# A change to a kernel

A Trainium2 kernel in raw Bass. Each change is traced through the code before it is run; then its result is given, and at the end why.

## The inputs

From the reference program:

~~~python
kernel_name = 'mk_prb_d1_jaxref_r4_306c30'
_drawn_inputs = setup_inputs
def setup_inputs(seed: int=0):
    np.random.seed(seed)
    _w = jnp.asarray
    def _L0_attn_setup():
        import jax, jax.numpy as jnp
        import numpy as np
        import math
        NH, NKV, D = (32, 8, 128)
        def _alibi_slopes(n):
            cp2 = 2 ** math.floor(math.log2(n))
            base = 2.0 ** (-8.0 / cp2)
            slopes = base ** np.arange(1, cp2 + 1, dtype=np.float32)
            if cp2 != n:
                extra_base = 2.0 ** (-4.0 / cp2)
                extra = extra_base ** np.arange(1, 1 + 2 * (n - cp2), 2, dtype=np.float32)
                slopes = np.concatenate([slopes, extra])
            return slopes.astype(np.float32)
        key = jax.random.key(seed)
        k1, k2, k3 = jax.random.split(key, 3)
        B, S, H = (4, 256, 1024)
        qkv_out = NH * D + 2 * NKV * D
        return {'hidden_states': jax.random.normal(k1, (B, S, H), jnp.float32) * 0.02, 'w_qkv': jax.random.normal(k2, (H, qkv_out), jnp.float32) * 0.02, 'w_o': jax.random.normal(k3, (NH * D, H), jnp.float32) * 0.02}
    _L0_attn_in = _L0_attn_setup()
    def _L0_ffn_setup():
        import jax, jax.numpy as jnp
        import numpy as np
        RANKS = (8, 16, 32, 64)
        TOPK = 1
        SCALING = 1.0 / 4
        key = jax.random.key(seed)
        ks = jax.random.split(key, 7)
        D_IN, D_OUT, MAX_R, N_RANKS = (1024, 1024, 64, len(RANKS))
        B_, S_ = (4, 512)
        return {'hidden_states': jax.random.normal(ks[0], (B_, S_, D_IN), jnp.float32), 'W': jax.random.normal(ks[1], (D_OUT, D_IN), jnp.float32) * 0.02, 'b': jax.random.normal(ks[2], (D_OUT,), jnp.float32) * 0.02, 'A': jax.random.normal(ks[3], (MAX_R, D_IN), jnp.float32) * 0.02, 'B': jnp.zeros((D_OUT, MAX_R), jnp.float32) + jax.random.normal(ks[4], (D_OUT, MAX_R), jnp.float32) * 0.02, 'gate_w': jax.random.normal(ks[5], (N_RANKS, D_IN), jnp.float32) * 0.02, 'gate_b': jax.random.normal(ks[6], (N_RANKS,), jnp.float32) * 0.02}
    _L0_ffn_in = _L0_ffn_setup()
    _d = {'L0_attn_hidden_states': _L0_attn_in['hidden_states'], 'L0_attn_w_qkv': _L0_attn_in['w_qkv'], 'L0_attn_w_o': _L0_attn_in['w_o'], 'L0_ffn_W': _L0_ffn_in['W'], 'L0_ffn_b': _L0_ffn_in['b'], 'L0_ffn_A': _L0_ffn_in['A'], 'L0_ffn_B': _L0_ffn_in['B'], 'L0_ffn_gate_w': _L0_ffn_in['gate_w'], 'L0_ffn_gate_b': _L0_ffn_in['gate_b']}
    _x0 = _d['L0_attn_hidden_states']
    _d['L0_attn_hidden_states'] = jax.random.normal(jax.random.fold_in(jax.random.key(seed), 1), (4, 512, 1024), dtype=_x0.dtype)
    del _x0
    return _d
def setup_inputs(seed=0):
    import zlib
    import numpy as np
    out = dict(_drawn_inputs(seed))
    spreads = {}
    factors = {'L0_ffn_b': 3.562, 'L0_ffn_gate_b': 25.518}
    for name, (base, spread) in spreads.items():
        noise = np.random.default_rng([zlib.crc32(name.encode()), seed]).standard_normal(out[name].shape)
        drawn = base * np.exp(spread * noise) if base else spread * noise
        out[name] = jnp.asarray(drawn.astype(out[name].dtype))
    for name, factor in factors.items():
        out[name] = (out[name] * factor).astype(out[name].dtype)
    return out
~~~

## The kernel

This version passes the check below. Parts that the changes do not touch are left out, as marked.

~~~python
from contextlib import ExitStack
import numpy as np
import concourse.bass as bass
from concourse import mybir
ALU = mybir.AluOpType
ACT = mybir.ActivationFunctionType
AX = mybir.AxisListType
F32 = mybir.dt.float32
F32R = mybir.dt.float32r
P = 128
HIDDEN = 1024
HEADS = 32
KV_HEADS = 8
G = HEADS // KV_HEADS
D = 128
BATCH = 4
SEQ = 512
TOKENS = BATCH * SEQ
SCALE = float(D) ** -0.5
EPS = 1e-5
RANKS = (8, 16, 32, 64)
R = max(RANKS)
E = len(RANKS)
MASKED = 1e36
AG = R + E
LK = R + 1
PAIRS = BATCH // 2
TT = 8
KT = 4
QT = SEQ // P
NP = QT * (QT + 1) // 2 * P
OFF = [P * (i * (i + 1) // 2) for i in range(QT)]
TOFF = {0: 0, 1: 512, 3: 896, 2: 1024}
MATRICES = 7
VALUES, KEYS, FFN, Q0, Q1, Q2, Q3 = range(MATRICES)
QUERIES = {Q0: 0, Q1: 1, Q2: 2, Q3: 3}
STEPS = 7
STARTS = (0, 1, 3)
LAST = Q3
TOTAL = PAIRS * MATRICES * STEPS
UNITS = BATCH * HEADS
EARLY = 6
SETS = UNITS // G
PARTS = 2 * STEPS
SHARES = (range(0, 4), range(4, 7), range(7, 11), range(11, 14))
OUT_SUMS = ((0, 3), (0, 2), (0, 6), (0, 4), (1, 3), (1, 2), (1, 6), (1, 4))
SUM_SHARES = (range(0, 3), range(3, 4), range(4, 7), range(7, 8))
GROUPS = KV_HEADS
GROUP_UNITS = SETS // GROUPS * G
CHUNK = 128
CHUNKS = 8 * KV_HEADS
STEP_CHUNKS = (0, 1, 1, 2, 2, 1, 1)
LAST_CHUNKS = (1, 1, 1, 2, 2, 1, 0)
WO_ORDER = (0, 1, 6, 4, 3, 5, 2)
WO_HALVES = (slice(0, 3), slice(3, 7))
WO_PLACES = 11
ACC_PLACES = 3
def block_program(nc, x, w_all, w_o, w_ag, w_lora, gate_b, consts, out):
    with ExitStack() as ctx:
        base = 16512
        def at(name, offset, shape, dt=F32):
            return nc.alloc_sbuf_tensor_at(name, shape, dt, offset=base + offset)
        def sem(name):
            return ctx.enter_context(nc.semaphore(name))
        K = 1024
        x_hi = at("x_hi", 0, [P, STEPS, KT, SEQ], F32R)
        x_lo = at("x_lo", 56 * K, [P, STEPS, KT, SEQ], F32R)
        x_raw = at("x_raw", 56 * K, [P, STEPS, KT, SEQ])
        w_hi = at("w_hi", 112 * K, [P, 3, 1024], F32R)
        w_lo = at("w_lo", 124 * K, [P, 3, 1024], F32R)
        raw = [at(f"raw{i}", (136 + 8 * i) * K, [P, KT * 512]) for i in range(4)]
        res_a = at("res_a", 168 * K, [P, 4, 512])
        res_b = at("res_b", 176 * K, [P, 4, 512])
        res_hi = at("res_hi", 184 * K, [P, 4, 512], F32R)
        lora_hi = at("lora_hi", 184 * K, [P, HIDDEN], F32R)
        lora_lo = at("lora_lo", 188 * K, [P, HIDDEN], F32R)
        lora_raw = at("lora_raw", 176 * K, [P, HIDDEN])
        rows = at("rows", 16 * K, [P, TT, HIDDEN])
        ag_raw = at("ag_raw", 192 * K, [P, 8 * AG])
        ag_hi = at("ag_hi", 192 * K + 2176, [P, 8 * AG], F32R)
        ag_lo = at("ag_lo", 192 * K + 4352, [P, 8 * AG], F32R)
        ag_rows = at("ag_rows", 192 * K + 6528, [P, 1024])
        ag_out = at("ag_out", 192 * K + 10624, [P, TT, AG])
        u_mask = at("u_mask", 192 * K, [P, TT, R])
        u_hi = at("u_hi", 192 * K + 2176, [P, 1024], F32R)
        u_lo = at("u_lo", 192 * K + 6528, [P, 1024], F32R)
        d_hi = at("d_hi", 192 * K, [P, 512], F32R)
        d_lo = at("d_lo", 192 * K + 10624, [P, 512], F32R)
        wp_raw = [at(f"wp_raw{i}", (192 + 2 * i) * K, [P, 4, CHUNK]) for i in range(2)]
        wp = [at("wp_blocks", 196 * K, [P, 3, 2, CHUNK], F32R), at("wp_sums", 199 * K, [P, 4, 2, CHUNK], F32R)]
        rest = 192 * K + 12800
        ident = at("ident", rest, [P, P])
        stats = at("stats", rest + 512, [P, 2, 2, 6])
        moments = at("moments", rest + 640, [P, TT, 2])
        rstd = at("rstd", rest + 704, [P, TT])
        root = at("root", rest + 736, [P, TT])
        newton = at("newton", rest + 768, [P, TT])
        shift = at("shift", rest + 800, [P, TT])
        gbias = at("gbias", rest + 832, [P, E])
        gate_buf = at("gate_buf", rest + 864, [P, 2, TT, E])
        gate_col = at("gate_col", rest + 1120, [P, 10, TT])
        slopes = at("slopes", rest + 1440, [P, HEADS])
        neg_max = at("neg_max", rest + 1568, [P, QT])
        row_sum = at("row_sum", rest + 1600, [P, QT])
        row_inv = at("row_inv", rest + 1632, [P, QT])
        d_mask = at("d_mask", rest + 1664, [P, QT, R])
        q = at("q", 0, [P, 2, 2, SEQ], F32R)
        k = at("k", 8 * K, [P, 2, 2, SEQ], F32R)
        v = at("v", 16 * K, [P, 2, 2, SEQ], F32R)
# ... lines 110 to 114 left out
        pt_lo = at("pt_lo", 76 * K, [P, 2, NP], F32R)
        wo = [at(f"wo{i}", place_ * K, [P, 8, 2, CHUNK], F32R) for i, place_ in enumerate((*range(86, 158, 8), 34, 42))]
        op_hi = at("op_hi", 158 * K, [P, STEPS, 2, P], F32R)
        places = [i * K for i in (177, 178, 179, 54, 55, 32, 33)]
        op_lo = [at(f"op_lo{i}", place_, [P, 2, P], F32R) for i, place_ in enumerate(places)]
        op_raw = [at(f"op_raw{i}", place_, [P, 2, P]) for i, place_ in enumerate(places)]
        op_raw[6] = at("op_last", rest + 1664, [P, 2, P])
        acc = at("acc", 180 * K, [P, ACC_PLACES, 2, HIDDEN])
        qk_s = nc.dram_tensor("qk_s", (BATCH, HEADS + KV_HEADS, P, 2, SEQ), F32).ap()
        v_s = nc.dram_tensor("v_s", (BATCH, KV_HEADS, P, 2, QT, D), F32).ap()
        acc_s = nc.dram_tensor("acc_s", (TOKENS, HIDDEN), F32).ap()
        lora_s = nc.dram_tensor("lora_s", (2, LK, HIDDEN), F32).ap()
        wo_s = nc.dram_tensor("wo_s", (KV_HEADS, STEPS, P, 8, 2, CHUNK), F32).ap()
        banks = [ctx.enter_context(nc.psum_tensor(f"ps{i}", [P, 512], F32)) for i in range(8)]
# ... lines 129 to 132 left out
        SCORES = (3, 2, 1, 0)
# ... lines 134 to 173 left out
        s_lora_s = sem("s_lora_s")
        s_lora_in = sem("s_lora_in")
        s_ag_raw = sem("s_ag_raw")
        s_ag_hi = sem("s_ag_hi")
        s_ag_lo = sem("s_ag_lo")
        s_ag = sem("s_ag")
        s_ag_row = sem("s_ag_row")
        s_agt = sem("s_agt")
        s_ag_out = sem("s_ag_out")
        s_gate = sem("s_gate")
        s_gate_exp = sem("s_gate_exp")
        s_u = sem("s_u")
        s_ut = sem("s_ut")
        s_u_hi = sem("s_u_hi")
        s_u_lo = sem("s_u_lo")
        s_q = [sem(f"s_q{i}") for i in range(2)]
        s_k = [sem(f"s_k{i}") for i in range(2)]
        s_v = [sem(f"s_v{i}") for i in range(2)]
        s_wp_raw = [sem(f"s_wp_raw{i}") for i in range(2)]
        s_wp_sum = sem("s_wp_sum")
        s_wp_hi = sem("s_wp_hi")
        s_wp_lo = sem("s_wp_lo")
        s_wp_out = [sem(f"s_wp_out{i}") for i in range(2)]
        s_wo = [sem(f"s_wo{i}") for i in range(STEPS)]
        s_bias = sem("s_bias")
        s_scores = sem("s_scores")
        s_rest = sem("s_rest")
        s_neg_max = sem("s_neg_max")
        s_exp = sem("s_exp")
        s_inv = sem("s_inv")
        s_probs = sem("s_probs")
        s_pt = sem("s_pt")
        s_pt_hi = sem("s_pt_hi")
        s_pt_lo = sem("s_pt_lo")
        s_o = sem("s_o")
        s_at_raw = sem("s_at_raw")
        s_op_sum = sem("s_op_sum")
# ... lines 211 to 216 left out
        def number(pr, m, st):
            return (pr * MATRICES + m) * STEPS + st
        def place(n):
            return n // (MATRICES * STEPS), n // STEPS % MATRICES, n % STEPS
        def bank_of(n, s):
            return banks[4 * (n % 2) + s]
        def by_act(n):
            _, m, st = place(n)
            return m != FFN and st in (0, 2, 3)
        def drained(n, s):
            before = sum(by_act(i) == by_act(n) for i in range(n))
            return (s_drain_a if by_act(n) else s_drain_v), 4 * before + s + 1
        def split(n, half):
            return 2 * n + half + 1
        def sums(pr, m):
            return 4 * (pr * MATRICES + m)
        def plain(pr, m):
            return pr * (MATRICES - 1) + m - (m > FFN)
        def stored_h(pr, m, i):
            return 16 * (4 * plain(pr, m) + i)
        def stored(pr, m, i):
            return 16 * (2 * (pr * MATRICES + m) + i)
        def stores_h(pr, m, i):
            return stored_h(pr, m, i) + 16 * 3 * (4 * pr + (min(i, 4) if m == VALUES else 4))
        def stores_r(pr, m, i):
            return stored(pr, m, i) + 16 * 3 * (2 * pr + (min(i, 2) if m == VALUES else 2))
        WEIGHT = (0, 1, 0, 3, 2, 1, 3)
        SUM = {2: 3, 3: 1, 4: 2, 5: 4}
        def loaded(pr, m, st):
            g = pr * MATRICES + m
            return 16 * ((2 * g + 2) if st == 6 else (2 * g + 1) if WEIGHT[st] == 3 else g + 1)
        def turned(pr, t):
            return [bank_of(number(pr, VALUES, 0 if t == 0 else 1), c) for c in range(4)]
        def in_tiles(bank):
            return bank[:, :].rearrange("p (k c) -> p k c", k=KT)
        def unit(n):
            return n // (2 * G) % PAIRS, n // GROUP_UNITS, n // G % 2, n % G
        def fills(n):
            s, c = (n - 2) // G - 1, (n - 2) % G
            if s < 0 or s >= SETS:
                return []
            return [(s, part // STEPS, part % STEPS) for part in SHARES[c]]
        def shaped(n):
            s, c = (n - 1) // G - 1, (n - 1) % G
            if not 0 <= s < SETS:
                return s, [], []
            return s, [OUT_SUMS[i] for i in SUM_SHARES[c]], list(SHARES[c])
        def at_blocks(s, tile):
            one, two = at_raw[s % 2]
            first, second = slice(tile * P, (tile + 1) * P), slice((tile + 2) * P, (tile + 3) * P)
            return one[:, :, first], two[:, :, first], one[:, :, second], two[:, :, second]
        def op_source(s, part):
            tile, k = part // STEPS, part % STEPS
            b11, b21, _, b22 = at_blocks(s, tile)
            return {0: b11, 1: b21, 5: b22}.get(k, op_raw[k][:, :, :])
        def op_used(s, part):
            return PARTS * s + part - STEPS + 1
        def jobs(pr, m, st, part):
            if m not in QUERIES:
                return []
            counts = STEP_CHUNKS * QUERIES[m] + (LAST_CHUNKS if m == LAST else STEP_CHUNKS)[:st + 1]
            c = pr * CHUNKS // PAIRS + sum(counts[:-1])
            if counts[-1] == 1:
                return [(c, part)]
            return [(c + part, half) for half in range(2)] if counts[-1] else []
        def wo_place(group, step):
            return (STEPS * group + step) % WO_PLACES
        def used(group, step):
            turn_ = STEPS * group + step - WO_PLACES
            if turn_ < 0:
                return None
            last = SETS // GROUPS * (turn_ // STEPS + 1) - 1
            return PARTS * last + STEPS + turn_ % STEPS + 1
        block = ctx.enter_context(nc.Block())
        @block.sync
        def _(sp):
            sp.dma_start(ident[:, :], consts[:, SEQ:SEQ + P]).then_inc(s_ident, 16)
            def tokens(pr, t):
                if pr:
                    sp.wait_ge(s_bank, 4 * (number(pr - 1, LAST, t + 2) + 1))
                for j in range(2):
                    sp.dma_start(rows[:, 2 * t + j, :],
                                 x[bass.ds((pr * 2 + j) * SEQ + t * P, P), :]).then_inc(s_rows[2 * t + j], 16)
            def weights(pr, m, i, st):
                if st is not None:
                    sp.wait_ge(s_w_lo, split(number(pr, m, 0) + st, 1))
                sp.dma_start(raw[i][:, :], w_all[m, i]).then_inc(s_raw[i], 16)
            def chunk(c):
                sp.dma_start(wp_raw[c % 2][:, :, :], w_o[c]).then_inc(s_wp_raw[c % 2], 16)
            def operands_out(pr, m, st, part):
                if (m, st, part) == (Q0, 0, 0):
                    sp.wait_ge(s_bank, 4 * (number(pr, FFN, STEPS - 1) + 1))
                    chunk(pr * CHUNKS // PAIRS)
                    chunk(pr * CHUNKS // PAIRS + 1)
                for c, half in jobs(pr, m, st, part):
                    sp.wait_ge(s_wp_lo, 2 * c + half + 1)
                    sp.dma_start(wo_s[c // 8, WO_HALVES[half], :, c % 8].rearrange("k p l c -> p k l c"),
                                 wp[half][:, :, :, :].bitcast(F32)).then_inc(s_wp_out[half], 16)
                    if half and c % (CHUNKS // PAIRS) + 2 < CHUNKS // PAIRS:
                        chunk(c + 2)
            def operands_are_out(count):
                for half in range(2):
                    sp.wait_ge(s_wp_out[half], 16 * count)
            tokens(0, 0)
            tokens(0, 1)
            weights(0, 0, 0, None)
            tokens(0, 2)
            tokens(0, 3)
            for i in range(1, 4):
                weights(0, 0, i, None)
            for pr in range(PAIRS):
                for m in range(MATRICES):
                    if m == VALUES:
                        sp.wait_ge(s_xt, 2 * TT * (pr + 1))
                        operands_are_out(CHUNKS // PAIRS * pr)
                        sp.dma_start(ag_raw[:, :], w_ag).then_inc(s_ag_raw, 16)
                    follow = None if pr == PAIRS - 1 and m == MATRICES - 1 else (m + 1) % MATRICES
                    operands_out(pr, m, 0, 0)
                    operands_out(pr, m, 0, 1)
# ... lines 336 to 343 left out
                    sp.dma_start(raw[3][:, :], w_all[m, 3]).then_inc(s_raw[3], 16)
                    if m == LAST and follow is not None:
                        tokens(pr + 1, 0)
                    operands_out(pr, m, 2, 1)
                    operands_out(pr, m, 3, 0)
                    if follow is not None:
                        sp.wait_ge(s_w_lo, split(number(pr, m, 4), 1))
                        sp.dma_start(raw[2][:, :], w_all[follow, 2]).then_inc(s_raw[2], 16)
                        if m == LAST:
                            tokens(pr + 1, 1)
                    operands_out(pr, m, 3, 1)
                    operands_out(pr, m, 4, 0)
                    if follow is not None:
                        sp.wait_ge(s_w_lo, split(number(pr, m, 5), 1))
                        sp.dma_start(raw[1][:, :], w_all[follow, 1]).then_inc(s_raw[1], 16)
                        if m == LAST:
                            tokens(pr + 1, 2)
                    operands_out(pr, m, 4, 1)
                    operands_out(pr, m, 5, 0)
                    if follow is not None:
                        sp.wait_ge(s_w_lo, split(number(pr, m, 6), 1))
                        sp.dma_start(raw[3][:, :], w_all[follow, 3]).then_inc(s_raw[3], 16)
                        if m == LAST:
                            tokens(pr + 1, 3)
                    operands_out(pr, m, 5, 1)
                    operands_out(pr, m, 6, 0)
                    operands_out(pr, m, 6, 1)
            def out_operand(group, step):
                if used(group, step) is not None:
                    sp.wait_ge(s_fill, used(group, step))
                sp.dma_start(wo[wo_place(group, step)][:, :, :, :].bitcast(F32), wo_s[group, WO_ORDER.index(step)]).then_inc(s_wo[step], 16)
            def out_weights(n):
                if n == 1:
                    sp.wait_ge(s_bank, 4 * TOTAL)
                    operands_are_out(CHUNKS)
                if n in range(1, STEPS + 1):
                    out_operand(0, n - 1)
                group, since = n // GROUP_UNITS, n % GROUP_UNITS
                if since == 6 and group:
                    for step in range(4, STEPS):
                        out_operand(group, step)
                if since in range(10, 14) and group + 1 < GROUPS:
                    out_operand(group + 1, since - 10)
            def sums_home(pr, b, t):
                return bass.ds((pr * TT + b * QT + t) * P, P)
            def take_in(p):
                (pr, _, b, _), tile = unit(p // 2 * G), p % 2
                if p >= ACC_PLACES:
                    sp.wait_ge(s_out[p % ACC_PLACES], 32 * (p // ACC_PLACES))
                for half in range(2):
                    sp.dma_start(acc[:, p % ACC_PLACES, half, :], acc_s[sums_home(pr, b, tile + 2 * half), :]
                                 ).then_inc(s_acc_in[p % ACC_PLACES], 16)
            def put_out(p):
                (pr, g, b, _), tile = unit(p // 2 * G), p % 2
                sp.wait_ge(s_acc, STEPS * (p + 1))
                for half in range(2):
                    to = out if g == GROUPS - 1 else acc_s
                    sp.dma_start(to[sums_home(pr, b, tile + 2 * half), :], acc[:, p % ACC_PLACES, half, :]
                                 ).then_inc(s_out[p % ACC_PLACES], 16)
            def sums_in_and_out(n):
                if n == 3:
                    sp.wait_ge(s_store_h, stores_h(2, VALUES, 0))
                    sp.wait_ge(s_store_a, stores_r(2, VALUES, 0))
                    sp.wait_ge(s_store_b, stores_r(2, VALUES, 0))
                if n in range(3, 3 + ACC_PLACES):
                    take_in(n - 3)
                p, due = (n - 10) // 2, (n - 10) % 2 == 0
                if due and 0 <= p < 2 * SETS:
                    put_out(p)
                if not due and 0 <= p < 2 * SETS - ACC_PLACES:
                    take_in(p + ACC_PLACES)
            sp.wait_ge(s_bank, 4 * (number(PAIRS - 1, LAST, 2) + 1))
            for n in range(UNITS):
                pr, g, b, h = unit(n)
# ... lines 418 to 432 left out
                if n == 0:
                    sp.wait_ge(s_bank, 4 * (number(PAIRS - 1, LAST, 4) + 1))
                    sp.dma_start(dist[:, :], consts[:, 0:SEQ]).then_inc(s_dist, 16)
                out_weights(n)
# ... lines 437 to 442 left out
        def _(pool):
# ... lines 444 to 460 left out
            def store(m, pr, i, j, level, source, signal):
                b = pr * 2 + j
                if m == VALUES:
                    for t in range(QT):
                        pool.dma_start(v_s[b, 4 * i:4 * i + 4, :, level, t, :].rearrange("g p d -> p g d"),
                                       source[:, t, :].rearrange("p (g d) -> p g d", g=4)).then_inc(signal, 16)
                    return
                first = (HEADS if m == KEYS else 8 * QUERIES[m]) + 4 * i
                pool.dma_start(qk_s[b, first:first + 4, :, level, :].rearrange("h p c -> p h c"),
                               source).then_inc(signal, 16)
            def block_of(dram, pr, i, j):
                b = pr * 2 + j
                return dram[bass.ds(b * SEQ, SEQ), i * 512:(i + 1) * 512].rearrange("(t p) c -> p t c", p=P)
# ... lines 474 to 519 left out
            def out_sum(s, tile, k):
                b11, b21, b12, b22 = at_blocks(s, tile)
                to = op_raw[k][:, :, :]
                first, second = {3: (b12, b11), 2: (b22, op_raw[3][:, :, :]), 4: (b22, b12),
                                 6: (b21, op_raw[2][:, :, :])}[k]
                if k == 6 and (s or tile):
                    pool.wait_ge(s_op_lo, op_used(s, tile * STEPS + k))
                elif s or tile:
                    pool.wait_ge(s_fill, op_used(s, tile * STEPS + k))
                if k in (2, 6):
                    pool.wait_ge(s_op_sum, len(OUT_SUMS) * s + OUT_SUMS.index((tile, {2: 3, 6: 2}[k])) + 1)
                nc.gpsimd.tensor_tensor(to, first, second, ALU.subtract).then_inc(s_op_sum, 1)
            def out_low(s, part):
                if s or part >= STEPS:
                    pool.wait_ge(s_fill, op_used(s, part))
                pool.wait_ge(s_op_hi, PARTS * s + part + 1)
                nc.gpsimd.tensor_tensor(op_lo[part % STEPS][:, :, :], op_source(s, part),
                                        op_hi[:, part % STEPS].bitcast(F32), ALU.subtract).then_inc(s_op_lo, 1)
            for n in range(UNITS + G + 2):
                s, new_sums, new = shaped(n)
# ... lines 540 to 548 left out
        def _(pe):
            def product(to, st, mv, start, stop):
                (st_hi, st_lo), (mv_hi, mv_lo) = st, mv
                pe.matmul(to, st_hi, mv_hi, start=start, stop=False, skip_group_check=True)
                pe.matmul(to, st_hi, mv_lo, start=False, stop=False, skip_group_check=True)
                return pe.matmul(to, st_lo, mv_hi, start=False, stop=stop, skip_group_check=True)
            def operand(n, kt, s):
                _, m, st = place(n)
                slot, at_ = (2 * n + kt // 2) % 3, 512 * (kt % 2)
                if m in (VALUES, FFN):
                    mine, whole = slice(s * P, (s + 1) * P), slice(at_, at_ + 512)
                    return ((x_hi[:, st, kt, mine], x_lo[:, st, kt, mine]),
                            (w_hi[:, slot, whole], w_lo[:, slot, whole]))
                mine = slice(at_ + s * P, at_ + (s + 1) * P)
                return ((w_hi[:, slot, mine], w_lo[:, slot, mine]),
                        (x_hi[:, st, kt, :], x_lo[:, st, kt, :]))
            def free(n, s):
                if n >= 2:
                    pe.wait_ge(*drained(n - 2, s))
            def weights_ready(n, half):
                pe.wait_ge(s_w_lo, split(n, half))
            def lora(to, s, half, operands):
                mine, cols = slice(s * P, (s + 1) * P), slice(half * 512, (half + 1) * 512)
                u_h, u_l = operands
                return product(to[:, :], (u_h[0:LK, mine], u_l[0:LK, mine]),
                               (lora_hi[0:LK, cols], lora_lo[0:LK, cols]), False, True)
            first_batch, second_batch = [(u_hi[:, j * SEQ:(j + 1) * SEQ], u_lo[:, j * SEQ:(j + 1) * SEQ]) for j in range(2)]
            LORA = {1: (0, first_batch), 4: (1, second_batch), 5: (0, second_batch), 6: (1, (d_hi, d_lo))}
# ... lines 577 to 635 left out
            def first_step(pr):
                turn(pr, 1)
                first_tile(pr, 0)
                turn(pr, 2)
                first_tile(pr, 1)
                turn(pr, 3)
                first_tile(pr, 2)
                first_tile(pr, 3)
# ... lines 644 to 686 left out
            def after_between(pr, m, st):
                if m == KEYS and st == 0:
                    pe.wait_ge(s_ag_row, 2 * pr + 2)
                if m == KEYS and st == 3:
                    pe.wait_ge(s_ag_out, 2 * (pr + 1))
                if m == KEYS + 1 and st == 0:
                    pe.wait_ge(s_u_lo, 3 * (pr + 1))
            def scores(n):
# ... lines 695 to 698 left out
                for c, i in enumerate((3, 2, 0, 1)):
                    if n and i != 1:
                        pe.wait_ge(s_neg_max, QT * (n - 1) + (c + 1 if i else 4))
                    cut, keys = slice(i * P, (i + 1) * P), slice(0, (i + 1) * P)
                    if i == 0:
# ... lines 704 to 712 left out
            def transposes(n):
                pe.wait_ge(s_probs, n + 1)
                if n:
                    pe.wait_ge(s_pt_lo, 3 * n)
                for (to, _, _), blocks in zip(t_banks, (
                        [(0, i) for i in range(4)], [(1, 1), (1, 2), (1, 3), (3, 3)], [(2, 2), (2, 3)])):
                    if to is ps_t1 and n >= 2:
                        pe.wait_ge(s_at_raw, n // 2)
                    for c, (j, i) in enumerate(blocks):
                        last = pe.transpose(to[:, c * P:(c + 1) * P],
                                            probs[:, n % 2, OFF[i] + j * P:OFF[i] + (j + 1) * P], ident[:, :])
                    last.then_inc(s_pt, 1)
            def attend(n):
# ... lines 726 to 729 left out
                if first >= 2:
                    pe.wait_ge(s_at_raw, first // 2)
                for half, js in enumerate(((0, 1), (0, 1, 3, 2))):
                    for j in js:
# ... lines 734 to 780 left out
        def _(act):
            def high(to, source, signal):
                nc.scalar.activation(to, source, ACT.Copy).then_inc(signal, 1)
            def weights(n, half):
# ... lines 785 to 799 left out
            def deviation(pr, t):
                act.wait_ge(s_var, pr * QT + t + 1)
                two = slice(2 * t, 2 * t + 2)
                nc.scalar.activation(root[:, two], root[:, two], ACT.Sqrt).then_inc(s_std, 1)
            def normalised(pr, t):
                act.wait_ge(s_rstd, pr * QT + t + 1)
                for j in range(2):
                    tile = rows[:, 2 * t + j, :]
                    nc.scalar.activation(tile, tile, ACT.Identity, bias=shift[:, 2 * t + j:2 * t + j + 1],
                                         scale=rstd[:, 2 * t + j:2 * t + j + 1]).then_inc(s_xn, 1)
            def turned_tile(pr, t):
                i, mine = pr * QT + t, slice(t * P, (t + 1) * P)
                b11, b21, b12, b22 = (in_tiles(bank) for bank in turned(pr, t))
                act.wait_ge(s_xt, 4 * i + 1)
                high(x_hi[:, 0, :, mine], b11, s_x0_hi)
                for c, (slot, source) in enumerate(((4, b12), (5, b22), (1, b21))):
                    act.wait_ge(s_xt, 4 * i + (3, 4, 2)[c])
                    high(x_raw[:, slot, :, mine], source, s_x_raw)
            def second_tile(pr, t):
                i, mine = pr * QT + t, slice(t * P, (t + 1) * P)
                act.wait_ge(s_x_raw, 3 * i + 3)
                high(x_hi[:, 1, :, mine], x_raw[:, 1, :, mine], s_x1_hi)
            def operands(pr):
                for t in range(1, QT):
                    turned_tile(pr, t)
                    second_tile(pr, t - 1)
                    if t + 2 < QT:
                        deviation(pr, t + 2)
                        normalised(pr, t + 2)
                second_tile(pr, QT - 1)
            def later_operand(pr, m, st, half):
                if m != VALUES or st not in range(1, STEPS - 1):
                    return
                act.wait_ge(s_t, 3 * QT * (pr + 1))
                high(x_hi[:, st + 1, 2 * half:2 * half + 2, :], x_raw[:, st + 1, 2 * half:2 * half + 2, :], s_x_hi)
            def leave(n):
# ... lines 836 to 838 left out
                if st in (0, 2, 3):
# ... lines 840 to 842 left out
                    else:
                        act.wait_ge(s_store_a, stores_r(pr, m, 0 if st == 0 else 1))
                    for s in range(4):
                        act.wait_ge(s_bank, 4 * n + s + 1)
# ... lines 847 to 863 left out
            def gate_parts(pr, m, st):
                if m == VALUES and st == 0 and pr == 0:
                    act.wait_ge(s_lora_raw, 16)
                    high(lora_hi[0:LK, :], lora_raw[0:LK, :], s_lora_hi)
                if m == VALUES and st == 3:
                    act.wait_ge(s_ag_raw, 16 * (pr + 1))
                    high(ag_hi[:, :], ag_raw[:, :], s_ag_hi)
                if m == KEYS and st == 4:
                    act.wait_ge(s_gate, pr + 1)
                    nc.scalar.activation(gate_buf[:, 1], gate_buf[:, 1], ACT.Exp).then_inc(s_gate_exp, 1)
            def gate_ends(pr, m, st):
                if m == KEYS and st == 6:
                    act.wait_ge(s_ut, pr + 1)
                    n = number(pr, m, st)
                    for s, to in enumerate((u_hi[0:R, 0:512], u_hi[0:R, 512:1024], d_hi[0:R, :])):
                        high(to, bank_of(n + 1, s)[0:R, :], s_u_hi)
            def ahead(pr, m, st):
                if m == LAST and pr + 1 < PAIRS:
                    if st == 4:
                        deviation(pr + 1, 0)
# ... lines 884 to 887 left out
                    if st == 6:
                        turned_tile(pr + 1, 0)
                        deviation(pr + 1, 2)
                        normalised(pr + 1, 2)
                if m == LAST and pr + 1 == PAIRS and st == 6:
                    for c in range(QT):
                        exponential(0, c)
            def transposed(n):
                for i, (ps, to, width) in enumerate(t_banks):
                    act.wait_ge(s_pt, 3 * n + i + 1)
                    high(pt_hi[:, n % 2, to:to + width], ps[:, 0:width], s_pt_hi)
            def exponential(n, c):
                i = SCORES[c]
                act.wait_ge(s_neg_max, QT * n + c + 1)
                tile = probs[:, n % 2, OFF[i]:OFF[i] + (i + 1) * P]
                nc.scalar.activation(tile, tile, ACT.Exp, bias=neg_max[:, i:i + 1], scale=-1.0,
                                     accum_out=row_sum[:, i:i + 1]).then_inc(s_exp, 1)
            def outputs(n):
                s = n // G
                act.wait_ge(s_o, (n + 1) // 2)
                if s >= 2:
                    act.wait_ge(s_op_lo, PARTS * (s - 1))
                if n == 3:
                    act.wait_ge(s_store_a, stores_r(2, VALUES, 0))
                    act.wait_ge(s_store_b, stores_r(2, VALUES, 0))
                for half, bank in enumerate(o_banks):
                    last = nc.scalar.activation(at_raw[s % 2][n % G // 2][:, :, half * 2 * P:(half + 1) * 2 * P],
                                                bank[:, :].rearrange("p (u c) -> p u c", u=2), ACT.Copy)
                last.then_inc(s_at_raw, 1)
            def normalise(n):
                act.wait_ge(s_inv, n + 1)
                for i in range(QT):
                    tile = probs[:, n % 2, OFF[i]:OFF[i] + (i + 1) * P]
                    last = nc.scalar.activation(tile, tile, ACT.Copy, scale=row_inv[:, i:i + 1])
                last.then_inc(s_probs, 1)
            def out_high(s, part):
                k = part % STEPS
                if s or part >= STEPS:
                    act.wait_ge(s_fill, op_used(s, part))
                if k in (0, 1, 5):
                    act.wait_ge(s_at_raw, G // 2 * (s + 1))
                else:
                    act.wait_ge(s_op_sum, len(OUT_SUMS) * s + OUT_SUMS.index((part // STEPS, k)) + 1)
                high(op_hi[:, k], op_source(s, part), s_op_hi)
            def job(c, half):
                if c:
                    act.wait_ge(s_wp_out[half], 16 * c)
                if half:
                    act.wait_ge(s_wp_sum, 4 * (c + 1))
                else:
                    act.wait_ge(s_wp_raw[c % 2], 16 * (c // 2 + 1))
                high(wp[half][:, :, 0, :], wp_raw[c % 2][:, 1 - half:4, :], s_wp_hi)
            deviation(0, 0)
            normalised(0, 0)
            deviation(0, 1)
            turned_tile(0, 0)
            normalised(0, 1)
            weights(0, 0)
            weights(0, 1)
            deviation(0, 2)
            normalised(0, 2)
            for pr in range(PAIRS):
                operands(pr)
                for m in range(MATRICES):
                    for st in range(STEPS):
                        n = number(pr, m, st)
                        weights(n + 1, 0)
                        later_operand(pr, m, st, 0)
                        if m or st:
                            leave(n - 1)
                        gate_ends(pr, m, st)
                        later_operand(pr, m, st, 1)
                        for chunk in jobs(pr, m, st, 0):
                            job(*chunk)
                        weights(n + 1, 1)
                        gate_parts(pr, m, st)
                        ahead(pr, m, st)
                        for chunk in jobs(pr, m, st, 1):
                            job(*chunk)
                leave(number(pr, MATRICES - 1, STEPS - 1))
            for n in range(UNITS + G + 2):
# ... lines 969 to 975 left out
                if 1 <= n < UNITS:
                    for c in range(1, QT):
                        exponential(n, c)
                for part in new:
                    out_high(s, part)
                if EARLY <= n < UNITS:
                    normalise(n)
        @block.vector
        def _(dve):
            links = [0]
            def link(ins):
                links[0] += 1
                ins.then_inc(s_link, 1)
                dve.wait_ge(s_link, links[0])
            def low(to, source, high, signal):
                nc.vector.tensor_tensor(to, source, high.bitcast(F32), ALU.subtract).then_inc(signal, 1)
            def weights(n, half):
                if n >= TOTAL:
                    return
                dve.wait_ge(s_w_hi, split(n, half))
                low(w_lo[:, (2 * n + half) % 3, :], raw[WEIGHT[place(n)[2]]][:, half * 1024:(half + 1) * 1024],
                    w_hi[:, (2 * n + half) % 3, :], s_w_lo)
            def deviation(pr, t):
                for j in range(2):
                    dve.wait_ge(s_rows[2 * t + j], 16 * (pr + 1))
                    for half in range(2):
                        last = nc.vector.bn_stats(stats[:, j, half, :],
                                                  rows[:, 2 * t + j, half * 512:(half + 1) * 512])
                link(last)
                for j in range(2):
                    last = nc.vector.bn_aggr(moments[:, 2 * t + j, :], stats[:, j])
                link(last)
                two = slice(2 * t, 2 * t + 2)
                nc.vector.tensor_scalar(root[:, two], moments[:, two, 1], EPS, None, ALU.add).then_inc(s_var, 1)
            def reciprocals(pr, t):
                i = pr * QT + t
                two = slice(2 * t, 2 * t + 2)
                mean, variance = moments[:, two, 0], moments[:, two, 1]
                dve.wait_ge(s_std, i + 1)
                link(nc.vector.reciprocal(rstd[:, two], root[:, two]))
                link(nc.vector.scalar_tensor_tensor(newton[:, two], variance, EPS, rstd[:, two], ALU.add, ALU.mult))
                link(nc.vector.scalar_tensor_tensor(newton[:, two], newton[:, two], -0.5, rstd[:, two], ALU.mult, ALU.mult))
                link(nc.vector.scalar_tensor_tensor(rstd[:, two], newton[:, two], 1.5, rstd[:, two], ALU.add, ALU.mult))
                nc.vector.scalar_tensor_tensor(shift[:, two], mean, -1.0, rstd[:, two], ALU.mult,
                                               ALU.mult).then_inc(s_rstd, 1)
            def turned_tile(pr, t):
                i, mine = pr * QT + t, slice(t * P, (t + 1) * P)
                b11 = in_tiles(turned(pr, t)[0])
                dve.wait_ge(s_x_raw, 3 * i + 1)
                nc.vector.tensor_tensor(x_raw[:, 3, :, mine], x_raw[:, 4, :, mine], b11, ALU.subtract).then_inc(s_t1, 1)
                dve.wait_ge(s_x0_hi, i + 1)
                low(x_lo[:, 0, :, mine], b11, x_hi[:, 0, :, mine], s_x0_lo)
            def second_tile(pr, t):
                i, mine = pr * QT + t, slice(t * P, (t + 1) * P)
                dve.wait_ge(s_x1_hi, i + 1)
                dve.wait_ge(s_t, 3 * i + 3)
                low(x_lo[:, 1, :, mine], x_raw[:, 1, :, mine], x_hi[:, 1, :, mine], s_x1_lo)
            def operands(pr):
                for t in range(1, QT):
                    turned_tile(pr, t)
                    second_tile(pr, t - 1)
                    if t + 2 < QT:
                        deviation(pr, t + 2)
                        reciprocals(pr, t + 2)
                second_tile(pr, QT - 1)
            def later_operand(pr, m, st, half):
                if m != VALUES or st not in range(1, STEPS - 1):
                    return
                dve.wait_ge(s_x_hi, 10 * pr + 2 * (st - 1) + half + 1)
                part = slice(2 * half, 2 * half + 2)
                low(x_lo[:, st + 1, part, :], x_raw[:, st + 1, part, :], x_hi[:, st + 1, part, :], s_x_lo)
            def weight_sums(pr, m, st):
                a11, a12, a21, a22 = (r[:, :] for r in raw)
                g = pr * MATRICES + m
                if st == 0:
                    dve.wait_ge(s_raw[2], 16 * (g + 1))
                    dve.wait_ge(s_raw[3], 16 * (2 * g + 1))
                    nc.vector.tensor_tensor(a22, a21, a22, ALU.add).then_inc(s_sum, 1)
                    dve.wait_ge(s_sum, sums(pr, m) + 1)
                    nc.vector.tensor_tensor(a21, a11, a21, ALU.subtract).then_inc(s_sum, 1)
                    dve.wait_ge(s_w_lo, split(number(pr, m, 0), 1))
                    dve.wait_ge(s_sum, sums(pr, m) + 2)
                    nc.vector.tensor_tensor(a11, a22, a11, ALU.subtract).then_inc(s_sum, 1)
                if st == 1:
                    dve.wait_ge(s_w_lo, split(number(pr, m, 1), 1))
                    dve.wait_ge(s_sum, sums(pr, m) + 3)
                    nc.vector.tensor_tensor(a12, a12, a11, ALU.subtract).then_inc(s_sum, 1)
            def add(res, n, s):
                dve.wait_ge(s_bank, 4 * n + s + 1)
                nc.vector.tensor_tensor(res[:, s, :], bank_of(n, s)[:, :], res[:, s, :], ALU.add).then_inc(s_drain_v, 1)
# ... lines 1066 to 1088 left out
            def results(n):
                pr, m, st = place(n)
                if m == FFN or st not in (1, 4, 5):
                    return
                res = res_b if st == 5 else res_a
                dve.wait_ge(s_res_hi, 3 * plain(pr, m) + {1: 0, 4: 1, 5: 2}[st] + 1)
                low(res[:, :, :], res[:, :, :], res_hi[:, :, :], s_res_lo)
# ... lines 1096 to 1151 left out
            def gate_scores():
                z, d = gate_buf[:, 0], gate_buf[:, 1]
                link(nc.vector.tensor_tensor(z, ag_out[:, :, R:AG],
                                             gbias[:, :].unsqueeze(1).to_broadcast([P, TT, E]), ALU.add))
                link(nc.vector.tensor_reduce(gate_col[:, 0], z, AX.X, ALU.max))
                nc.vector.tensor_tensor(d, z, gate_col[:, 0].unsqueeze(2).to_broadcast([P, TT, E]),
                                        ALU.subtract).then_inc(s_gate, 1)
            def gate_weights(pr):
                p = gate_buf[:, 0]
                e, total, inv, top, rtop, weight, p01, p012 = gate_buf[:, 1], *(gate_col[:, i] for i in range(7))
                dve.wait_ge(s_gate_exp, pr + 1)
                link(nc.vector.tensor_reduce(total, e, AX.X, ALU.add))
                link(nc.vector.reciprocal(inv, total))
                link(nc.vector.tensor_tensor(p, e, inv.unsqueeze(2).to_broadcast([P, TT, E]), ALU.mult))
                nc.vector.tensor_tensor(p01, p[:, :, 0], p[:, :, 1], ALU.max)
                link(nc.vector.tensor_reduce(top, p, AX.X, ALU.max))
                nc.vector.tensor_tensor(p012, p01, p[:, :, 2], ALU.max)
                link(nc.vector.reciprocal(rtop, top))
# ... lines 1170 to 1186 left out
            def bias_of(h):
                nc.vector.tensor_scalar(bias[:, h, :], dist[:, :], slopes[:, h:h + 1], None, ALU.mult).then_inc(s_bias, 1)
            def next_bias(g, h):
                dve.wait_ge(s_bias, (g - 1) * G + h + 1)
                nc.vector.tensor_scalar(bias[:, h, :], bias[:, h, :], slopes[:, g * G + h:g * G + h + 1], None,
                                        ALU.mult).then_inc(s_bias, 1)
            def maxima(n):
# ... lines 1194 to 1197 left out
                for c, i in enumerate(SCORES):
# ... lines 1199 to 1201 left out
                    if i == 1:
                        first = probs[:, n % 2, 0:P]
                        nc.vector.tensor_tensor(first, score_rest, bias[:, h, SEQ - P:SEQ], ALU.add).then_inc(s_rest, 1)
                    if i == 0:
                        dve.wait_ge(s_rest, n + 1)
                        added = to
                    nc.vector.tensor_tensor_reduce(
                        out=to, in0=score_bank[i], in1=added, scale=-SCALE, scalar=3e38,
                        op0=ALU.add, op1=ALU.min, accum_out=neg_max[:, i:i + 1]).then_inc(s_neg_max, 1)
                if b == 1 and pr == PAIRS - 1 and g + 1 < GROUPS:
                    dve.wait_ge(s_neg_max, QT * (n + 1))
                    next_bias(g + 1, h)
            def inverses(n):
                dve.wait_ge(s_exp, QT * (n + 1))
                if n:
                    dve.wait_ge(s_probs, n)
                nc.vector.reciprocal(row_inv[:, :], row_sum[:, :]).then_inc(s_inv, 1)
                if n < EARLY:
                    dve.wait_ge(s_inv, n + 1)
                    for i in range(QT):
                        tile = probs[:, n % 2, OFF[i]:OFF[i] + (i + 1) * P]
                        last = nc.vector.tensor_scalar(tile, tile, row_inv[:, i:i + 1], None, ALU.mult)
                    last.then_inc(s_probs, 1)
            def transposed(n):
                for i, (ps, to, width) in enumerate(t_banks):
                    dve.wait_ge(s_pt_hi, 3 * n + i + 1)
                    low(pt_lo[:, n % 2, to:to + width], ps[:, 0:width], pt_hi[:, n % 2, to:to + width], s_pt_lo)
            def add_fill(s, tile, k):
                p = 2 * s + tile
                f = STEPS * p + k
                half, second = {0: (0, 0), 1: (0, 0), 2: (0, 1), 3: (1, 1), 4: (1, 1), 5: (0, 1), 6: (1, 0)}[k]
                dve.wait_ge(s_acc_in[p % ACC_PLACES], 32 * (p // ACC_PLACES + 1))
                dve.wait_ge(s_fill, f + 1)
                before = f - {1: 1, 4: 1, 5: 3}.get(k, 7)
                if before >= 0:
                    dve.wait_ge(s_acc, before + 1)
                to = acc[:, p % ACC_PLACES, second, half * 512:(half + 1) * 512]
                nc.vector.tensor_tensor(to, fill[f % 2][:, :], to, ALU.add).then_inc(s_acc, 1)
            def job(c, half):
                dve.wait_ge(s_wp_hi, 2 * c + half + 1)
                if half:
                    dve.wait_ge(s_wp_sum, 4 * (c + 1))
                low(wp[half][:, :, 1, :], wp_raw[c % 2][:, 1 - half:4, :], wp[half][:, :, 0, :], s_wp_lo)
                if half:
                    return
                a21, a11, a12, a22 = (wp_raw[c % 2][:, i, :] for i in range(4))
                nc.vector.tensor_tensor(a21, a11, a21, ALU.subtract).then_inc(s_wp_sum, 1)
                dve.wait_ge(s_wp_lo, 2 * c + 1)
                dve.wait_ge(s_wp_sum, 4 * c + 1)
                nc.vector.tensor_tensor(a22, a22, a21, ALU.subtract).then_inc(s_wp_sum, 1)
                dve.wait_ge(s_wp_sum, 4 * c + 2)
                nc.vector.tensor_tensor(a12, a12, a22, ALU.subtract).then_inc(s_wp_sum, 1)
                nc.vector.tensor_tensor(a11, a22, a11, ALU.add).then_inc(s_wp_sum, 1)
            deviation(0, 0)
            reciprocals(0, 0)
            deviation(0, 1)
            reciprocals(0, 1)
            turned_tile(0, 0)
            weights(0, 0)
            weights(0, 1)
            deviation(0, 2)
            reciprocals(0, 2)
            for pr in range(PAIRS):
                operands(pr)
                for m in range(MATRICES):
                    for st in range(STEPS):
# ... lines 1268 to 1277 left out
                        later_operand(pr, m, st, 1)
                        for chunk in jobs(pr, m, st, 0):
                            job(*chunk)
                        weights(n + 1, 1)
                        if st == 0:
                            weight_sums(pr, m, st)
                        gate_parts(pr, m, st)
                        ahead(pr, m, st)
                        for chunk in jobs(pr, m, st, 1):
                            job(*chunk)
                leave(number(pr, MATRICES - 1, STEPS - 1))
            for n in range(UNITS + G + 2):
# ... lines 1290 to 1300 left out
def constants():
    row = np.arange(P)[:, None]
    rel = row - (np.arange(SEQ)[None, :] - (SEQ - P))
    dist = np.where(rel >= 0, np.sqrt(np.maximum(rel, 0).astype(np.float32)), np.float32(MASKED))
    slopes = np.float32(2.0 ** (-8.0 / HEADS)) ** np.arange(1, HEADS + 1, dtype=np.float32)
    ratios = slopes.astype(np.float64)
    ratios[G:] = ratios[G:] / ratios[:-G]
    ratios[:G] /= -SCALE
    rows = np.broadcast_to(ratios, (P, HEADS))
    return np.concatenate([dist, np.eye(P), rows], axis=1).astype(np.float32)
def blocks(matrix):
    return matrix.reshape(2, KT, P, 2, 512).transpose(3, 0, 2, 1, 4).reshape(4, P, KT * 512)
def chunks(matrix):
    by = matrix.reshape(GROUPS, 2, 2, P, 2, 4, CHUNK).transpose(0, 2, 5, 3, 4, 1, 6)
    four = np.stack([by[..., half, pair, :] for half, pair in ((1, 0), (0, 0), (0, 1), (1, 1))], axis=4)
    return four.reshape(CHUNKS, P, 4, CHUNK)
def kernel(L0_attn_hidden_states, L0_attn_w_qkv, L0_attn_w_o, L0_ffn_W, L0_ffn_b, L0_ffn_A, L0_ffn_B,
# ... lines 1318 to 1336 left out
    args = [nc.dram_tensor(n, a.shape, F32, kind="ExternalInput").ap() for n, a in arrays.items()]
    out = nc.dram_tensor("out", (TOKENS, HIDDEN), F32, kind="ExternalOutput").ap()
# ... lines 1339 to 1342 left out
~~~

## The check

Each version is built for the chip and then run in the instruction-level simulator with its race detector on. The run must end, and the outputs must be finite and agree with the reference within bounds. A version can fail by a data race, a semaphore race, a deadlock, NaN or inf, wrong values, a read of memory that it has not written, or a refusal by the build. The simulator fills memory that was never written with NaN and refuses most reads of bytes that still belong to an earlier tile.

## Change 1, to the kernel above

~~~diff
--- before.py
+++ after.py
@@ -49,8 +49,8 @@
 GROUP_UNITS = SETS // GROUPS * G
 CHUNK = 128
 CHUNKS = 8 * KV_HEADS
-STEP_CHUNKS = (0, 1, 1, 2, 2, 1, 1)
-LAST_CHUNKS = (1, 1, 1, 2, 2, 1, 0)
+STEP_HALVES = (0, 1, 1, 1, 1, 1, 2, 2, 2, 2, 1, 1, 1, 0)
+WP_PLACES = 3
 WO_ORDER = (0, 1, 6, 4, 3, 5, 2)
 WO_HALVES = (slice(0, 3), slice(3, 7))
 WO_PLACES = 11
@@ -86,8 +86,9 @@
         u_lo = at("u_lo", 192 * K + 6528, [P, 1024], F32R)
         d_hi = at("d_hi", 192 * K, [P, 512], F32R)
         d_lo = at("d_lo", 192 * K + 10624, [P, 512], F32R)
-        wp_raw = [at(f"wp_raw{i}", (192 + 2 * i) * K, [P, 4, CHUNK]) for i in range(2)]
-        wp = [at("wp_blocks", 196 * K, [P, 3, 2, CHUNK], F32R), at("wp_sums", 199 * K, [P, 4, 2, CHUNK], F32R)]
+        rest = 205 * K
+        wp_raw = [at(f"wp_raw{i}", (192 + 2 * i) * K, [P, 4, CHUNK]) for i in range(WP_PLACES)]
+        wp = [at("wp_blocks", 198 * K, [P, 3, 2, CHUNK], F32R), at("wp_sums", 201 * K, [P, 4, 2, CHUNK], F32R)]
         rest = 192 * K + 12800
         ident = at("ident", rest, [P, P])
         stats = at("stats", rest + 512, [P, 2, 2, 6])
@@ -189,7 +190,7 @@
         s_q = [sem(f"s_q{i}") for i in range(2)]
         s_k = [sem(f"s_k{i}") for i in range(2)]
         s_v = [sem(f"s_v{i}") for i in range(2)]
-        s_wp_raw = [sem(f"s_wp_raw{i}") for i in range(2)]
+        s_wp_raw = [sem(f"s_wp_raw{i}") for i in range(WP_PLACES)]
         s_wp_sum = sem("s_wp_sum")
         s_wp_hi = sem("s_wp_hi")
         s_wp_lo = sem("s_wp_lo")
@@ -274,11 +275,8 @@
         def jobs(pr, m, st, part):
             if m not in QUERIES:
                 return []
-            counts = STEP_CHUNKS * QUERIES[m] + (LAST_CHUNKS if m == LAST else STEP_CHUNKS)[:st + 1]
-            c = pr * CHUNKS // PAIRS + sum(counts[:-1])
-            if counts[-1] == 1:
-                return [(c, part)]
-            return [(c + part, half) for half in range(2)] if counts[-1] else []
+            first = CHUNKS // PAIRS * 2 * pr + sum(STEP_HALVES) * QUERIES[m] + sum(STEP_HALVES[:2 * st + part])
+            return [(i // 2, i % 2) for i in range(first, first + STEP_HALVES[2 * st + part])]
         def wo_place(group, step):
             return (STEPS * group + step) % WO_PLACES
         def used(group, step):
@@ -302,18 +300,18 @@
                     sp.wait_ge(s_w_lo, split(number(pr, m, 0) + st, 1))
                 sp.dma_start(raw[i][:, :], w_all[m, i]).then_inc(s_raw[i], 16)
             def chunk(c):
-                sp.dma_start(wp_raw[c % 2][:, :, :], w_o[c]).then_inc(s_wp_raw[c % 2], 16)
+                sp.dma_start(wp_raw[c % WP_PLACES][:, :, :], w_o[c]).then_inc(s_wp_raw[c % WP_PLACES], 16)
             def operands_out(pr, m, st, part):
                 if (m, st, part) == (Q0, 0, 0):
                     sp.wait_ge(s_bank, 4 * (number(pr, FFN, STEPS - 1) + 1))
-                    chunk(pr * CHUNKS // PAIRS)
-                    chunk(pr * CHUNKS // PAIRS + 1)
+                    for i in range(WP_PLACES):
+                        chunk(pr * CHUNKS // PAIRS + i)
                 for c, half in jobs(pr, m, st, part):
                     sp.wait_ge(s_wp_lo, 2 * c + half + 1)
                     sp.dma_start(wo_s[c // 8, WO_HALVES[half], :, c % 8].rearrange("k p l c -> p k l c"),
                                  wp[half][:, :, :, :].bitcast(F32)).then_inc(s_wp_out[half], 16)
-                    if half and c % (CHUNKS // PAIRS) + 2 < CHUNKS // PAIRS:
-                        chunk(c + 2)
+                    if half and c % (CHUNKS // PAIRS) + WP_PLACES < CHUNKS // PAIRS:
+                        chunk(c + WP_PLACES)
             def operands_are_out(count):
                 for half in range(2):
                     sp.wait_ge(s_wp_out[half], 16 * count)
@@ -935,8 +933,8 @@
                 if half:
                     act.wait_ge(s_wp_sum, 4 * (c + 1))
                 else:
-                    act.wait_ge(s_wp_raw[c % 2], 16 * (c // 2 + 1))
-                high(wp[half][:, :, 0, :], wp_raw[c % 2][:, 1 - half:4, :], s_wp_hi)
+                    act.wait_ge(s_wp_raw[c % WP_PLACES], 16 * (c // WP_PLACES + 1))
+                high(wp[half][:, :, 0, :], wp_raw[c % WP_PLACES][:, 1 - half:4, :], s_wp_hi)
             deviation(0, 0)
             normalised(0, 0)
             deviation(0, 1)
@@ -1241,10 +1239,10 @@
                 dve.wait_ge(s_wp_hi, 2 * c + half + 1)
                 if half:
                     dve.wait_ge(s_wp_sum, 4 * (c + 1))
-                low(wp[half][:, :, 1, :], wp_raw[c % 2][:, 1 - half:4, :], wp[half][:, :, 0, :], s_wp_lo)
+                low(wp[half][:, :, 1, :], wp_raw[c % WP_PLACES][:, 1 - half:4, :], wp[half][:, :, 0, :], s_wp_lo)
                 if half:
                     return
-                a21, a11, a12, a22 = (wp_raw[c % 2][:, i, :] for i in range(4))
+                a21, a11, a12, a22 = (wp_raw[c % WP_PLACES][:, i, :] for i in range(4))
                 nc.vector.tensor_tensor(a21, a11, a21, ALU.subtract).then_inc(s_wp_sum, 1)
                 dve.wait_ge(s_wp_lo, 2 * c + 1)
                 dve.wait_ge(s_wp_sum, 4 * c + 1)
~~~

### Trace

1. The hunks in order.
 - Constants: `STEP_CHUNKS` and `LAST_CHUNKS` go; `STEP_HALVES` (14 entries) and `WP_PLACES = 3` come.
 - Memory: `rest = 205 * K` is added; `wp_raw` becomes three tiles at 192, 194 and 196 K; `wp_blocks` moves to 198 K and `wp_sums` to 201 K.
 - Semaphores: `s_wp_raw` has three members.
 - `jobs`: now counts half-chunks per (step, part).
 - Sync queue: `chunk` and `operands_out` use modulo 3 and prefetch three chunks.
 - ACT `job` and DVE `job`: modulo 3 for the `wp_raw` slot and its count.

2. Schedule of halves. `STEP_HALVES` sums to 0+1·5+2·4+1·3+0 = 16 halves, or 8 chunks per query matrix. Four queries give 32 chunks, which is `CHUNKS // PAIRS`.
 First trip, Q0 pair 0: index 1 (st 0, part 1) gives (0,0); index 2 gives (0,1); index 6 (st 3, part 0) gives i = 5, 6, so (2,1),(3,0).
 Last trip, pair 0 `LAST`: first = 48, and index 12 (st 6, part 0) gives i = 63, so (31,1). Pair 1 starts at i = 64, so (32,0). Every half appears once and in increasing order, so `2 * c + half + 1` still names the right count.

3. `wp_raw` counts. Do the waits match with three places? `16 * (c // WP_PLACES + 1)`: c = 0 needs 16 on semaphore 0, c = 3 needs 32. For c = 32, slot 2 has had c = 2, 5, ..., 29 before it, ten loads, so load 11 is 176 = 16·(10+1). c = 63: slot 0, 22 loads, 352. The prefetch guard is `c % 32 + 3 < 32`; the last chunk prefetched from inside pair 0 is 31, and pair 1 loads 32, 33 and 34 itself. Counts agree.

4. Reuse of a `wp_raw` slot. `chunk(c + 3)` follows `sp.wait_ge(s_wp_lo, 2 * c + half + 1)` with half = 1. That increment comes from DVE's second `low`, which waited `s_wp_hi` at 2c+2 (both ACT reads done) and `s_wp_sum` at 4(c+1) (all four sum writes done). No overwrite hazard remains. Two loads in flight on one semaphore cannot occur, since c's data was consumed first.

5. Could (c,1),(c+1,0) in one part deadlock? ACT's `job(c+1, 0)` waits `s_wp_out[0]` at 16(c+1). The store of (c,0) was issued by the sync queue after `s_wp_lo` at 2c+1, from an earlier part. The half-1 wait `s_wp_out[1]` at 16c needs (c-1,1), also earlier. `s_wp_sum` at 4(c+1) comes from DVE's half-0 job, earlier too. The sync queue visits parts in the same order as both engines. On the printed lines the waits run forward only.

6. Bytes, as the region is tight. Each `wp_raw` is 4·128·4 = 2048 B, filling 192 K to 198 K. `wp_blocks` is 3·2·128·4 = 3072 B, from 198 K to 201 K. `wp_sums` is 4·2·128·4 = 4096 B, from 201 K = 205824 to 205 K = 209920.
 The added `rest = 205 * K` looks as if it moves the following tiles past that end. The diff's next context line is still `rest = 192 * K + 12800`, which runs after it and wins: rest = 196608 + 12800 = 209408, which is 204.5 K. Then `ident = at("ident", rest, [P, P])` holds 128·4 = 512 B, from 209408 to 209920.
 The last 512 bytes of `wp_sums` are therefore exactly `ident`. In the old layout `wp_sums` ended at 203 K, clear of it. Explicit offsets overlap all over this kernel, so no printed line makes the build object.

7. Which write lands there? In `[4, 2, CHUNK]` the last 128 elements are index (3, 1, :), the low part of the fourth operand. DVE's `low(wp[half][:, :, 1, :], ...)` with half = 1 writes them. ACT writes only index 0, so it stays below. Each half-1 job from Q0 of pair 0 onwards replaces `ident` by float32r remainders, and the only printed load of `ident` is the first sync DMA.

8. Who reads `ident` afterwards? `transposes(n)` does, with `pe.transpose(..., probs..., ident[:, :])`. The token turns of pair 1 presumably do too: `turn` is left out, but the results of the turns are used through `turned(pr, t)`. A matmul against identity is what the Trainium skill's TensorE page describes for a transpose, `out = in.T @ identity`, so damaged contents would give finite wrong values.

9. Is any of these reads also unordered with a write? For pair 0 the turns and gate transposes precede Q0, behind the completion of FFN that the sync queue waits for before loading chunk 0, so those reads are ordered.
 For pair 1, tile 0 is turned early: ACT calls `turned_tile(pr + 1, 0)` in `ahead` at `LAST`, st 6. Its target banks are those of n = 49, odd, so banks 4 to 7, last holding n = 47 (`LAST`, st 5). That step is drained by DVE, because `by_act` takes only steps 0, 2 and 3. By the pattern of the ACT loop, that drain falls in `leave(n - 1)` during st 6, just before `jobs(pr, m, st, 0)`, which is (31,1) by step 2: the write on `ident`.

10. Follow both sides of that point. PE's turn needs the normalised rows (`s_xn`) and the drain of n = 47; neither depends on DVE's later `low` for (31,1). DVE's `low` waits `s_wp_hi` at 64 and `s_wp_sum` at 128. Those come from ACT's `high` and from DVE itself, and ACT's job waits only for the wo store and the sums. No printed wait makes DVE wait for the PE turn, or the turn for this `low`. TensorE and VectorE run independently except through semaphores, as the Trainium skill's architecture page states. The PE body of `turn` is left out, so an extra wait there cannot be excluded. Earlier half-1 writes such as (30,1), at st 5, precede the drain and are ordered.

11. Remaining places. `acc` (180 K to 204 K) is taken in after `operands_are_out(CHUNKS)` on the sync queue. The pair-1 `ag_raw` load waits `operands_are_out(32)`, so the gate tiles under 205 K follow all the stores. `wp_raw[2]` at 196 K lies inside the gate region and is loaded after the FFN wait. New operands keep their dtypes and shapes. These places hold.

12. Weighing. The overlap of `wp_sums` with `ident` is certain from the printed offsets. The damaged identity would make wrong values at the final comparison on any schedule. The DVE write of half (31,1) beside PE's early turn of pair 1's first tile appears unordered, and the race detector would meet that during the run, before any comparison. The forecast is a data race on the bytes of `ident`, with wrong values as the next likeliest result should an unseen wait order the turn.

Verdict before the run: it fails with a data race (chance of passing: 4 in 100).

### Result

The version read memory that it had not written, or went out of bounds.

~~~text
RuntimeError: Attempt to read data for sbuf tensor ident_80 (id: 37) accessed memory that's potentially conflicting with
  - wp_sums_79 (line 62, 
~~~

## Trying a fix

Step 6 found it: the message's ident_80 occupies offsets 209408 to 209920, the last 512 bytes of wp_sums_79. The message is cut after "line 62". The surviving `rest = 192 * K + 12800` cancels the added `rest = 205 * K`; removing it moves every tile placed from `rest` clear.

~~~diff
--- before.py
+++ after.py
@@ -90,5 +90,4 @@
         wp_raw = [at(f"wp_raw{i}", (192 + 2 * i) * K, [P, 4, CHUNK]) for i in range(WP_PLACES)]
         wp = [at("wp_blocks", 198 * K, [P, 3, 2, CHUNK], F32R), at("wp_sums", 201 * K, [P, 4, 2, CHUNK], F32R)]
-        rest = 192 * K + 12800
         ident = at("ident", rest, [P, P])
         stats = at("stats", rest + 512, [P, 2, 2, 6])
~~~

`ident` then starts at 209920, where `wp_sums` ends. The last printed tiles, `d_mask` and `op_last`, end at 212608; with `base` 16512 that is 229120, under the 229376 bytes of a partition. The gate tiles end at 209408. Slot counts, job order and waits hold on the printed lines. The remaining risk is a left-out tile placed by a fixed offset in the moved range, or a second fault hidden by the first. Chance of passing: 90 in 100.

The patched version passed the check.

The run confirms that the patched version builds, ends and agrees with the reference within bounds; it was not run on a chip. The patch cures the fault: `ident` now starts where `wp_sums` ends, and the three `wp_raw` places and the half-chunk schedule stay. It gives up 512 bytes at the end of the partition, leaving 256 after the last printed tiles. No other printed place needs mending.

## Why change 1 failed

The rule that decides the case is the check's own: most reads of bytes that another tile has taken since are refused, and the message shows that refusal. Which read tripped it is not printed; a PE transpose is likely. Before the change `wp_sums` ended at 203 K, below `ident`, so the one printed load of `ident` stayed good for the whole kernel.

A chip would be harmed: the code overwrites the identity operand with remainders and no printed line reloads it, so later transposes would give wrong numbers (not run).

The trace in hindsight. Steps 6 and 7 found the overlap and the writer correctly. Step 8 then drew the wrong consequence for this check: "damaged contents would give finite wrong values". It assumed the read would go through. The check as stated refuses most reads of bytes that hold another tile's data, and here the comparison was never reached; `wp_sums` written last and `ident` read next was enough to forecast a refused read.

Step 12 repeated the error of step 8 with "wrong values at the final comparison on any schedule", and it ranked the race of steps 9 and 10 first. That race rests on `turn`, `leave` and `ahead`, which are wholly or partly left out, and no run shows it. Even if real, it lies at the end of pair 0 on the same bytes. The patched version separates the two tiles, so it has neither this overlap nor that race.

Step 6's remark that explicit offsets overlap all over the kernel is true, but it bears only on the build, not on who owns the bytes at a read.

To carry over. When a change moves tiles with hand-set offsets and reassigns a base name, check which assignment is in force at each `at(...)` and add up the end of the last moved tile. If a long-lived constant such as `ident` lies inside it and is read after the new write without a reload, this checker refuses most such reads before any value is compared.
